# A change to a kernel

A Trainium2 kernel in Tile. Each change is traced through the code before it is run; then its result is given, and at the end why.

## The inputs

The reference program's inputs, by name, type and shape:

~~~text
x: float32 [3327, 512]
adj: int32 [3327, 3327]
L0_gnn_W: float32 [512, 512]
L0_gnn_a: float32 [128]
L0_gnn_gamma: float32 [512]
L0_gnn_beta: float32 [512]
L1_gnn_W_self: float32 [512, 512]
L1_gnn_b_self: float32 [512]
L1_gnn_W_nb: float32 [512, 512]
L1_gnn_b_nb: float32 [512]
L1_gnn_W_comb: float32 [1024, 512]
L1_gnn_b_comb: float32 [512]
L2_gnn_W: float32 [8, 512, 64]
L2_gnn_a1: float32 [8, 64]
L2_gnn_a2: float32 [8, 64]
L3_gnn_W: float32 [8, 512, 64]
L3_gnn_a: float32 [8, 128]
~~~

## The kernel

This version passes the check below. Parts that the changes do not touch are left out, as marked.

~~~python
from contextlib import ExitStack
from itertools import zip_longest
import concourse.bass as bass
import concourse.tile as tile
from concourse import mybir
from concourse.masks import make_identity
from concourse._compat import with_exitstack
F32 = mybir.dt.float32
BF16 = mybir.dt.bfloat16
I32 = mybir.dt.int32
I8 = mybir.dt.int8
U8 = mybir.dt.uint8
U16 = mybir.dt.uint16
AF = mybir.ActivationFunctionType
ALU = mybir.AluOpType
ET = mybir.EngineType
AX = mybir.AxisListType
PSUM = bass.MemoryType.PSUM
DRAM = bass.MemoryType.DRAM
P = 128
H = 8
F = 64
D = H * F
KC = D // P
BANK = 512
ALPHA = 0.2
EPS = 1e-5
OFF = -128.0
NONE = -1.0e30
NQ = 4
RANGE = 7
GB = 64
CAPS = (22, 15, 13, 12, 11, 10, 9, 9, 9) + 4 * (8,) + 6 * (7,) + 11 * (6,) + 21 * (5,) + (4,)
HALF = 64
BATCH = 4
WB = 16
LNB = 5
ROW = H * (F + 1) + H
UNIT = 3
SUNIT = 2
SROWS = 8
SAHEAD = 2
SMALL = 53.0
SHIFT = 20.0
GATS = (("L0_gnn_W", "L0_a_i", "L0_a_j"), ("L2_gnn_W", "L2_gnn_a1", "L2_gnn_a2"), ("L3_gnn_W", "L3_a_i", "L3_a_j"))
@with_exitstack
def general(ctx: ExitStack, tc: tile.TileContext, t: dict, out: bass.AP):
    nc = tc.nc
    N = out.shape[0]
    NP = t["x"].shape[0]
    NB = NP // P
    QW = NP // NQ
    def used(c):
        return min(P, N - c * P)
    n_ranges = -(-NB // RANGE)
    ranges, at = [], 0
# ... lines 57 to 60 left out
    dram = ctx.enter_context(tc.tile_pool(name="dram", bufs=1, space=DRAM))
    const = ctx.enter_context(tc.tile_pool(name="const", bufs=1))
    x1 = dram.tile([NP, D], F32, name="x1")
    x2 = dram.tile([NP, D], F32, name="x2")
    x3 = dram.tile([NP, D], F32, name="x3")
    bias_dram = dram.tile([NP, NP], BF16, name="bias_dram")
    recip_dram = dram.tile([1, NP], F32, name="recip_dram")
    ident = const.tile([P, P], F32, name="ident")
    make_identity(nc, ident)
    ones = const.tile([P, P], F32, name="ones")
    nc.vector.memset(ones, 1.0)
    ones_bf = const.tile([P, P], BF16, name="ones_bf")
    nc.vector.memset(ones_bf, 1.0)
    eps_t = const.tile([P, 1], F32, name="eps_t")
    nc.vector.memset(eps_t, EPS)
    maskT = const.tile([P, NB, NP], I8, name="maskT")
    with tc.tile_pool(name="setup", bufs=2) as sp, tc.tile_pool(name="setup1", bufs=1) as s1, tc.tile_pool(
        name="deg_ps", bufs=1, space=PSUM
    ) as dps:
        nbk = -(-NP // BANK)
        deg_ps = dps.tile([P, nbk, BANK], F32, name="deg_ps")
        for c in range(NB):
            a = sp.tile([P, NP], I32, name="adjT_i", tag="adjT_i")
            nc.sync.dma_start(a, t["adjT"][c * P : (c + 1) * P, :])
            m = sp.tile([P, NP], BF16, name="mask_bf", tag="mask_bf")
# ... lines 86 to 92 left out
        deg = s1.tile([P, NP], F32, name="deg")
# ... lines 94 to 96 left out
        alone = s1.tile([P, NP], BF16, name="alone")
# ... lines 98 to 100 left out
        rec = s1.tile([1, NP], F32, name="rec")
# ... lines 102 to 106 left out
    def normed(pool, xin, c):
        xt = pool.tile([P, D], F32, name="ln_x", tag="ln_x", bufs=3)
        nc.sync.dma_start(xt, xin[c * P : (c + 1) * P, :])
        st = pool.tile([P, nc.vector.BN_STATS_DIM], F32, name="ln_st", tag="ln_st", bufs=3)
        nc.vector.bn_stats(st, xt)
        mv = pool.tile([P, nc.vector.BN_AGGR_DIM], F32, name="ln_mv", tag="ln_mv", bufs=3)
        nc.vector.bn_aggr(mv, st)
        rs = pool.tile([P, 1], F32, name="ln_rs", tag="ln_rs", bufs=3)
        nc.scalar.activation(rs, mv[:, 1:2], AF.Sqrt, bias=eps_t)
        nc.vector.reciprocal(rs, rs)
        nc.vector.tensor_scalar(xt, xt, mv[:, 0:1], rs, ALU.subtract, ALU.mult)
        return xt
    def gat(layer, xin, W, a_i, a_j, finish):
        with ExitStack() as lx:
            keep = lx.enter_context(tc.tile_pool(name=f"keep{layer}", bufs=1))
            ldram = lx.enter_context(tc.tile_pool(name=f"ldram{layer}", bufs=1, space=DRAM))
            d_dram = ldram.tile([H, NP], F32, name=f"d_dram{layer}")
            uv_dram = ldram.tile([2 * H, NP], F32, name=f"uv_dram{layer}")
            V = keep.tile([P, NB, H, F + 1], F32, name=f"V{layer}")
            nc.gpsimd.memset(V[:, :, :, F : F + 1], 1.0)
            sd = keep.tile([P, 2 * H, NB], F32, name=f"sd{layer}")
            d02 = keep.tile([P, H, NB], F32, name=f"d02{layer}")
            uv = keep.tile([P, 2 * H, NB], F32, name=f"uv{layer}")
            def to_rows(pool, psum, src, k, dst):
                flat = src.rearrange("p r c -> p (r c)")
                rows = dst.rearrange("r (c p) -> (r c) p", p=P)
                for s in range(0, k * NB, P):
                    n = min(P, k * NB - s)
                    ps = psum.tile([P, BANK], F32, name="tr_ps", tag="tr_ps")
                    nc.tensor.transpose(ps[:n, :P], flat[:, s : s + n], ident)
                    sb = pool.tile([P, P], F32, name="tr_sb", tag="tr_sb", bufs=2)
                    nc.vector.tensor_copy(sb[:n, :], ps[:n, :P])
                    nc.sync.dma_start(rows[s : s + n, :], sb[:n, :])
            with tc.tile_pool(name=f"proj{layer}", bufs=1) as pp, tc.tile_pool(
                name=f"proj_ps{layer}", bufs=2, space=PSUM
            ) as pps:
                Wt = pp.tile([P, KC, D], F32, name="Wt")
                nc.sync.dma_start(Wt, W.rearrange("(kc p) o -> p kc o", p=P))
                WA = pp.tile([P, KC, 2 * H], F32, name="WA")
                for k, a in enumerate((a_i, a_j)):
                    ab = pp.tile([P, D], F32, name="a_bc", tag="a_bc", bufs=2)
                    nc.sync.dma_start(ab, a.partition_broadcast(P))
                    for kc in range(KC):
                        pr = pp.tile([P, D], F32, name="wa_pr", tag="wa_pr", bufs=2)
# ... lines 151 to 154 left out
                for c in range(NB):
                    xt = normed(pp, xin, c)
                    tp = pps.tile([P, KC, P], F32, name="h_ps", tag="h_ps")
                    for kc in range(KC):
                        nc.tensor.transpose(tp[:, kc, :], xt[:, kc * P : (kc + 1) * P], ident)
                    hT = pp.tile([P, KC, P], F32, name="hT", tag="hT", bufs=2)
                    nc.scalar.activation(hT, tp, AF.Relu)
                    wh = pps.tile([P, D], F32, name="wh_ps", tag="wh_ps")
                    sp_ = pps.tile([P, BANK], F32, name="sd_ps", tag="sd_ps")
# ... lines 164 to 173 left out
            with tc.tile_pool(name=f"mx{layer}", bufs=2) as mp, tc.tile_pool(
                name=f"mx_ps{layer}", bufs=2, space=PSUM
            ) as mps:
                part = mp.tile([P, H, NB, NQ], F32, name="part", tag="part", bufs=1)
                for q in range(NQ):
                    q0 = q * QW
                    rows = []
                    for h in range(H):
                        dr = mp.tile([P, QW], F32, name="d_row", tag="d_row", bufs=H + 2)
                        nc.sync.dma_start(dr, d_dram[h, q0 : q0 + QW].partition_broadcast(P))
                        rows.append(dr)
                    for c in range(NB):
                        mb = mp.tile([P, QW], BF16, name="mb", tag="mb", bufs=3)
                        if layer == 0:
                            a = mp.tile([P, QW], I32, name="adj_i", tag="adj_i", bufs=2)
# ... lines 189 to 193 left out
                        for h in range(H):
                            junk = mp.tile([P, QW], BF16, name="junk", tag="junk", bufs=2)
# ... lines 196 to 198 left out
                m = mp.tile([P, H, NB], F32, name="m", tag="m", bufs=1)
# ... lines 200 to 206 left out
            with tc.tile_pool(name=f"att{layer}", bufs=2) as ap, tc.tile_pool(
                name=f"acc_ps{layer}", bufs=2, space=PSUM
            ) as aps, tc.tile_pool(name=f"ot_ps{layer}", bufs=2, space=PSUM) as ops:
                for r0, nb in ranges:
# ... lines 211 to 213 left out
                    hp = ap.tile([P, RANGE, D], F32, name="hp", tag="hp", bufs=1)
                    for h in range(H):
                        ur = ap.tile([P, RANGE * P], F32, name="u_row", tag="u_row")
                        nc.sync.dma_start(ur[:, :w], uv_dram[h, i0 : i0 + w].partition_broadcast(P))
                        vr = ap.tile([P, RANGE * P], F32, name="v_row", tag="v_row")
                        nc.sync.dma_start(vr[:, :w], uv_dram[H + h, i0 : i0 + w].partition_broadcast(P))
                        acc = aps.tile([P, 2, BANK], F32, name="acc", tag="acc")
                        for c in range(NB):
                            e = ap.tile([P, RANGE * P], F32, name="e", tag="e", bufs=3)
# ... lines 223 to 227 left out
                            pe = ap.tile([P, RANGE * P], F32, name="pe", tag="pe", bufs=2)
# ... lines 229 to 238 left out
                        oT = ap.tile([F + 1, RANGE * P], F32, name="oT", tag="oT", bufs=1)
                        for b in range(ns):
                            nc.scalar.copy(oT[:, b * sw : (b + 1) * sw], acc[: F + 1, b, :sw])
                        tp = ops.tile([P, RANGE, F + 1], F32, name="ot_ps", tag="ot_ps")
# ... lines 243 to 246 left out
                        rd = ap.tile([P, RANGE, 1], F32, name="rd", tag="rd")
# ... lines 248 to 255 left out
    def elu_into(xin, dst):
        def finish(r0, nb, hp, pool):
            for b in range(nb):
                c = r0 + b
                k = used(c) if dst is out else P
                xr = pool.tile([P, D], F32, name="fin_x", tag="fin_x")
                nc.sync.dma_start(xr, xin[c * P : (c + 1) * P, :])
                ng = pool.tile([P, D], F32, name="fin_e", tag="fin_e")
# ... lines 264 to 270 left out
    hp_dram = dram.tile([NP, D], F32, name="hp_dram")
    def spill(r0, nb, hp, pool):
        nc.sync.dma_start(
            hp_dram[r0 * P : (r0 + nb) * P, :].rearrange("(b p) o -> p b o", p=P), hp[:, :nb, :]
        )
    gat(0, t["x"], t["L0_gnn_W"], t["L0_a_i"], t["L0_a_j"], spill)
    with tc.tile_pool(name="bn", bufs=1) as bp, tc.tile_pool(name="bn_ps", bufs=1, space=PSUM) as bps:
        y = bp.tile([P, NB, D], F32, name="bn_y")
        for c in range(NB):
            nc.sync.dma_start(y[:, c, :], hp_dram[c * P : (c + 1) * P, :])
        gam = bp.tile([P, D], F32, name="gam")
        nc.sync.dma_start(gam, t["L0_gnn_gamma"].partition_broadcast(P))
        bet = bp.tile([P, D], F32, name="bet")
        nc.sync.dma_start(bet, t["L0_gnn_beta"].partition_broadcast(P))
        mean_ps = bps.tile([P, D], F32, name="mean_ps")
# ... lines 286 to 288 left out
        mean = bp.tile([P, D], F32, name="bn_mean")
        nc.vector.tensor_scalar_mul(mean, mean_ps, 1.0 / N)
        var_ps = bps.tile([P, D], F32, name="var_ps")
        for c in range(NB):
            k = used(c)
            nc.vector.tensor_tensor(y[:, c, :], y[:, c, :], mean, ALU.subtract)
            sq = bp.tile([P, D], F32, name="bn_sq", tag="bn_sq", bufs=2)
            nc.scalar.activation(sq, y[:, c, :], AF.Square)
            nc.tensor.matmul(var_ps, ones[:k, :], sq[:k, :], start=(c == 0), stop=(c == NB - 1))
        sc = bp.tile([P, D], F32, name="bn_sc")
        nc.scalar.activation(sc, var_ps, AF.Sqrt, bias=eps_t, scale=1.0 / N)
        nc.vector.reciprocal(sc, sc)
        nc.vector.tensor_tensor(sc, sc, gam, ALU.mult)
        for c in range(NB):
            xr = bp.tile([P, D], F32, name="bn_x", tag="bn_x", bufs=3)
# ... lines 304 to 308 left out
    G = 2
    GW = G * P
    JH = 2
    with ExitStack() as sx:
        hh_pool = sx.enter_context(tc.tile_pool(name="sage_h", bufs=1))
        hh = hh_pool.tile([P, NB, D], F32, name="sage_h")
        with tc.tile_pool(name="sage_ln", bufs=1) as lp:
# ... lines 316 to 318 left out
        gp = sx.enter_context(tc.tile_pool(name="sage", bufs=1))
        ags = sx.enter_context(tc.tile_pool(name="sage_agg", bufs=1, space=PSUM))
        gps = sx.enter_context(tc.tile_pool(name="sage_ps", bufs=2, space=PSUM))
        Ws = gp.tile([P, KC, D], F32, name="Ws")
        nc.sync.dma_start(Ws, t["L1_gnn_W_self"].rearrange("(kc p) o -> p kc o", p=P))
        Wn = gp.tile([P, KC, D], F32, name="Wn")
        nc.sync.dma_start(Wn, t["L1_gnn_W_nb"].rearrange("(kc p) o -> p kc o", p=P))
        Wc = gp.tile([P, 2 * KC, D], F32, name="Wc")
        nc.sync.dma_start(Wc, t["L1_gnn_W_comb"].rearrange("(kc p) o -> p kc o", p=P))
        bsn = gp.tile([P, 2, KC], F32, name="bsn")
# ... lines 329 to 331 left out
        bc = gp.tile([P, D], F32, name="bc")
        nc.sync.dma_start(bc, t["L1_gnn_b_comb"].partition_broadcast(P))
        for g0 in range(0, NB, G):
            nb = min(G, NB - g0)
            i0, w = g0 * P, nb * P
            agg = ags.tile([P, KC, BANK], F32, name="agg", tag="agg")
            for j0 in range(0, NB, JH):
                nj = min(JH, NB - j0)
                mf = gp.tile([P, JH, GW], F32, name="mf", tag="mf", bufs=2)
# ... lines 341 to 354 left out
            rr = gp.tile([P, GW], F32, name="rr", tag="rr", bufs=2)
            nc.sync.dma_start(rr[:, :w], recip_dram[0, i0 : i0 + w].partition_broadcast(P))
            aggT = gp.tile([P, KC, GW], F32, name="aggT", tag="aggT")
            for kc in range(KC):
                nc.vector.tensor_tensor(aggT[:, kc, :w], agg[:, kc, :w], rr[:, :w], ALU.mult)
            hT = gp.tile([P, KC, GW], F32, name="sage_hT", tag="sage_hT")
            for b in range(nb):
                tp = gps.tile([P, KC, P], F32, name="sage_tp", tag="sage_tp")
# ... lines 363 to 365 left out
            comb = gp.tile([P, 2, KC, GW], F32, name="comb", tag="comb")
            for k, (Wx, src) in enumerate(((Ws, hT), (Wn, aggT))):
                for fc in range(KC):
                    ps = gps.tile([P, BANK], F32, name="sage_f", tag="sage_tp")
# ... lines 370 to 378 left out
            for b in range(nb):
                c = g0 + b
                xr = gp.tile([P, D], F32, name="sage_x", tag="sage_x", bufs=2)
                nc.sync.dma_start(xr, x1[c * P : (c + 1) * P, :])
                ps = gps.tile([P, D], F32, name="sage_o", tag="sage_o")
# ... lines 384 to 392 left out
                o = gp.tile([P, D], F32, name="sage_out", tag="sage_out", bufs=1)
# ... lines 394 to 398 left out
def products(ctx, tc, t):
    nc = tc.nc
    pool = ctx.enter_context(tc.tile_pool(name="wa", bufs=1))
    WA = pool.tile([P, 3, KC, 2 * H], F32, name="WA")
    ok = pool.tile([1, 1], I32, name="ok")
    with tc.tile_pool(name="wa1", bufs=1) as wp, tc.tile_pool(name="wa_ps", bufs=1, space=PSUM) as wps:
        ones = wp.tile([P, P], F32, name="wa_ones")
        nc.vector.memset(ones, 1.0)
        sq = wp.tile([P, 3, KC, 2, H], F32, name="wa_sq")
        for l, (wn, ai, aj) in enumerate(GATS):
            Wt = wp.tile([P, KC, D], F32, name="wa_w", tag="wa_w", bufs=2)
            nc.sync.dma_start(Wt, t[wn].rearrange("(kc p) o -> p kc o", p=P))
            for k, an in enumerate((ai, aj)):
                ab = wp.tile([P, D], F32, name="wa_bc", tag="wa_bc", bufs=2)
                nc.sync.dma_start(ab, t[an].partition_broadcast(P))
                for kc in range(KC):
                    pr = wp.tile([P, D], F32, name="wa_pr", tag="wa_pr", bufs=2)
# ... lines 416 to 424 left out
        ps = wps.tile([P, 3, 2 * H], F32, name="wa_n")
# ... lines 426 to 434 left out
        m = wp.tile([1, 1], F32, name="wa_m")
# ... lines 436 to 439 left out
    def __init__(self, NP):
        self.G = NP // GB
        assert len(CAPS) == self.G
        self.first, self.n = [], 0
        for cap in CAPS:
            self.first.append(self.n)
            self.n += cap
        self.runs = []
        for g, cap in enumerate(CAPS):
            if self.runs and self.runs[-1][2] == cap:
                self.runs[-1][1] += 1
            else:
                self.runs.append([g, 1, cap])
    def batches(self, g, most):
        cap = CAPS[g]
        n = -(-cap // most)
        at = self.first[g]
        for b in range(n):
            w = cap // n + (b < cap % n)
            yield at, w
            at += w
def constants(ctx, tc, N):
    nc = tc.nc
    const = ctx.enter_context(tc.tile_pool(name="fconst", bufs=1))
    c = {}
    c["ident"] = ident = const.tile([P, P], F32, name="fident")
    make_identity(nc, ident)
    c["ones"] = ones = const.tile([P, P], F32, name="fones")
    nc.vector.memset(ones, 1.0)
    c["eps"] = eps_t = const.tile([P, 1], F32, name="feps")
    nc.vector.memset(eps_t, EPS)
    c["down"] = down = const.tile([P, 1], F32, name="fdown")
    nc.vector.memset(down, -SHIFT)
    c["less"] = less = const.tile([P, 1], F32, name="fless")
    nc.vector.memset(less, -1.0)
    c["real"] = real = const.tile([P, 1], F32, name="freal")
    nc.gpsimd.iota(real, pattern=[[0, 1]], base=0, channel_multiplier=1, allow_small_or_imprecise_dtypes=True)
    nc.vector.tensor_scalar(real, real, float((N - 1) % P), None, ALU.is_le)
    c["pow"] = pw = const.tile([P, WB], F32, name="fpow")
    pi = const.tile([P, WB], I32, name="fpow_i")
# ... lines 480 to 484 left out
    c["bit"] = bit = const.tile([P, WB], U16, name="fbit")
# ... lines 486 to 488 left out
class Projection:
    last, pb = "wh_ps", 1
    def __init__(self, tc, cs, N, wl, xin, W, WA, table, r_dram, pool, psum, hb=2):
        self.__dict__.update(locals())
        nc = tc.nc
        self.Wt = pool.tile([P, KC, D], F32, name="fWt")
        nc.sync.dma_start(self.Wt, W.rearrange("(kc p) o -> p kc o", p=P))
        self.NB = xin.shape[0] // P
        self.hs = pool.tile([P, self.NB, KC], F32, name="hs")
        self.norms = Norms(tc, cs, pool, psum, xin, hb)
    def block(self, c):
        nc, pp, pps, WA, wl = self.tc.nc, self.pool, self.psum, self.WA, self.wl
        hT = self.norms.block(c, self.hs)
        wh = pps.tile([P, D], F32, name="wh_ps", tag="wh_ps", bufs=1)
        sd = pps.tile([P, BANK], F32, name="sd_ps", tag="sd_ps", bufs=1)
        for kc in range(KC):
            nc.tensor.matmul(sd[:, :H], hT[:, kc, :], WA[:, wl, kc, H:], start=(kc == 0), stop=(kc == KC - 1))
        for kc in range(KC):
            nc.tensor.matmul(sd[:H, P : 2 * P], WA[:, wl, kc, :H], hT[:, kc, :], start=(kc == 0), stop=(kc == KC - 1))
        for kc in range(KC):
            nc.tensor.matmul(wh, hT[:, kc, :], self.Wt[:, kc, :], start=(kc == 0), stop=(kc == KC - 1))
        row = pp.tile([P, ROW], F32, name="v_row", tag="v_row", bufs=3)
        V = row[:, : H * (F + 1)].rearrange("p (h f) -> p h f", f=F + 1)
        nc.scalar.activation(V[:, :, F : F + 1], sd[:, :H].rearrange("p (h o) -> p h o", o=1), AF.Exp)
        nc.scalar.activation(row[:, H * (F + 1) :], sd[:, :H], AF.Exp, scale=-0.8, bias=self.cs["down"])
        rr = pp.tile([H, P], F32, name="r_row", tag="r_row", bufs=2)
        nc.vector.tensor_scalar(rr, sd[:H, P : 2 * P], -SMALL, SMALL, ALU.max, ALU.min)
        nc.scalar.activation(rr, rr, AF.Exp, scale=0.8, bias=self.cs["down"][:H])
        n = P // GB
        nc.sync.dma_start(
            self.r_dram[c * n : (c + 1) * n, :, :].rearrange("g h i -> h g i"), rr.rearrange("h (g i) -> h g i", i=GB)
# ... lines 520 to 523 left out
    def end(self):
        nc, pp = self.tc.nc, self.pool
        hm = pp.tile([P, KC], F32, name="hm")
        nc.vector.tensor_reduce(hm, self.hs.rearrange("p c k -> p k c"), AX.X, ALU.add)
        mp = self.psum.tile([P, D], F32, name="mean_ps", tag=self.last, bufs=self.pb)
        for kc in range(KC):
            nc.tensor.matmul(mp[0:1, :], hm[:, kc : kc + 1], self.Wt[:, kc, :], start=(kc == 0), stop=(kc == KC - 1))
        mean = pp.tile([1, D], F32, name="mean")
# ... lines 532 to 536 left out
def rsqrt(nc, pool, cs, v, scale=1.0, bufs=3):
    n = v.shape[1]
    y = pool.tile([P, n], F32, name="rs_y", tag=f"rs_y{n}", bufs=bufs)
    g = pool.tile([P, n], F32, name="rs_g", tag=f"rs_g{n}", bufs=bufs)
    nc.scalar.activation(g, v, AF.Ln, scale=scale, bias=cs["eps"])
    nc.scalar.activation(y, g, AF.Exp, scale=-0.5)
    def step():
        h = pool.tile([P, n], F32, name="rs_h", tag=f"rs_h{n}", bufs=bufs)
        nc.vector.tensor_scalar(h, v, -0.5 * scale, -0.5 * EPS, ALU.mult, ALU.add)
        if n == 1:
            nc.vector.tensor_scalar(g, y, y, h, ALU.mult, ALU.mult)
        else:
            nc.vector.tensor_tensor(g, y, y, ALU.mult)
            nc.vector.tensor_tensor(g, g, h, ALU.mult)
        nc.vector.scalar_tensor_tensor(y, g, 1.5, y, ALU.add, ALU.mult)
        return y
    return step
class Following:
    def __init__(self, tc, cs, N, wl, W, WA, table, r_dram, pool, psum, pb=1):
        self.__dict__.update(locals())
        nc = tc.nc
        self.NB = table.shape[0] // P
        self.Wt = pool.tile([P, KC, D], F32, name=f"fWt{wl}")
        nc.sync.dma_start(self.Wt, W.rearrange("(kc p) o -> p kc o", p=P))
        self.hs = pool.tile([P, self.NB, KC], F32, name=f"hs{wl}")
        self.early, self.ready = [], []
    def begin(self, c, xt):
        self.early.append(self.norm(c, xt))
    def tick(self):
        if self.ready and next(self.ready[0], None) is None:
            self.ready.pop(0)
        for g in list(self.early):
            hx = next(g)
            if hx is not None:
                self.early.remove(g)
                self.ready.append(self.rest(*hx))
    def drain(self):
        while self.early or self.ready:
            self.tick()
        self.end()
    last = "p_ps"
    end = Projection.end
    def norm(self, c, xt):
        nc, pp, cs = self.tc.nc, self.pool, self.cs
        junk = pp.tile([P, D], F32, name="ln_j", tag="ln_j", bufs=1)
        st = pp.tile([P, 4], F32, name="ln_s", tag="ln_s", bufs=3)
        nc.scalar.activation(junk, xt, AF.Identity, accum_out=st[:, 0:1])
        nc.scalar.mul(st[:, 1:2], st[:, 0:1], -1.0 / D)
        nc.scalar.activation(junk, xt, AF.Square, bias=st[:, 1:2], accum_out=st[:, 2:3])
        step = rsqrt(nc, pp, cs, st[:, 2:3], 1.0 / D)
        yield
        y = step()
        if c == self.NB - 1:
            nc.vector.tensor_tensor(y, y, cs["real"], ALU.mult)
        yield
        hx = pp.tile([P, D], F32, name="ln_h", tag="ln_h", bufs=3)
        nc.scalar.mul(st[:, 3:4], st[:, 1:2], y)
        nc.scalar.activation(hx, xt, AF.Identity, scale=y, bias=st[:, 3:4])
        yield c, hx
    def rest(self, c, hx):
        nc, pp, WA, wl = self.tc.nc, self.pool, self.WA, self.wl
        tp = self.psum.tile([P, KC, P], F32, name="p_ps", tag="p_ps", bufs=self.pb)
        for kc in range(KC):
            nc.tensor.transpose(tp[:, kc, :], hx[:, kc * P : (kc + 1) * P], self.cs["ident"])
        hT = pp.tile([P, KC, P], F32, name="hT", tag="hT", bufs=2)
        for kc in range(KC):
            nc.scalar.activation(hT[:, kc, :], tp[:, kc, :], AF.Relu, accum_out=self.hs[:, c, kc : kc + 1])
        yield True
        sd = self.psum.tile([P, BANK], F32, name="p_sd", tag="p_ps", bufs=self.pb)
        for kc in range(KC):
            nc.tensor.matmul(sd[:, :H], hT[:, kc, :], WA[:, wl, kc, H:], start=(kc == 0), stop=(kc == KC - 1))
        for kc in range(KC):
            nc.tensor.matmul(sd[:H, P : 2 * P], WA[:, wl, kc, :H], hT[:, kc, :], start=(kc == 0), stop=(kc == KC - 1))
        row = pp.tile([P, ROW], F32, name="v_row", tag="v_row", bufs=2)
        V = row[:, : H * (F + 1)].rearrange("p (h f) -> p h f", f=F + 1)
        nc.scalar.activation(V[:, :, F : F + 1], sd[:, :H].rearrange("p (h o) -> p h o", o=1), AF.Exp)
        nc.scalar.activation(row[:, H * (F + 1) :], sd[:, :H], AF.Exp, scale=-0.8, bias=self.cs["down"])
        rr = pp.tile([H, P], F32, name="r_row", tag="r_row", bufs=2)
        nc.scalar.copy(rr, sd[:H, P : 2 * P])
        yield True
        nc.vector.tensor_scalar(rr, rr, -SMALL, SMALL, ALU.max, ALU.min)
        wh = self.psum.tile([P, D], F32, name="p_wh", tag="p_ps", bufs=self.pb)
        for kc in range(KC):
            nc.tensor.matmul(wh, hT[:, kc, :], self.Wt[:, kc, :], start=(kc == 0), stop=(kc == KC - 1))
        yield True
        nc.scalar.activation(rr, rr, AF.Exp, scale=0.8, bias=self.cs["down"][:H])
        n = P // GB
        nc.sync.dma_start(
            self.r_dram[c * n : (c + 1) * n, :, :].rearrange("g h i -> h g i"), rr.rearrange("h (g i) -> h g i", i=GB)
        )
# ... lines 627 to 629 left out
        yield None
class Norms:
    def __init__(self, tc, cs, pool, psum, xin, hb):
        self.__dict__.update(locals())
        self.NB = xin.shape[0] // P
        self.have = {}
    def prepare(self, c0):
# ... lines 637 to 639 left out
        mv = pool.tile([P, LNB, nc.vector.BN_AGGR_DIM], F32, name="ln_mv", tag="ln_mv", bufs=2)
        ng = pool.tile([P, LNB, 1], F32, name="ln_ng", tag="ln_ng", bufs=2)
        for k in range(n):
            c = c0 + k
            xt = pool.tile([P, D], F32, name="ln_x", tag="ln_x", bufs=LNB + 3)
            nc.sync.dma_start(xt, self.xin[c * P : (c + 1) * P, :])
            st = pool.tile([P, nc.vector.BN_STATS_DIM], F32, name="ln_st", tag="ln_st", bufs=3)
# ... lines 647 to 655 left out
    def block(self, c, hs):
# ... lines 657 to 659 left out
        xt, rs, ng = self.have.pop(c)
        nc.scalar.activation(xt, xt, AF.Identity, scale=rs, bias=ng)
        tp = self.psum.tile([P, KC, P], F32, name="h_ps", tag="h_ps", bufs=self.hb)
        for kc in range(KC):
            nc.tensor.transpose(tp[:, kc, :], xt[:, kc * P : (kc + 1) * P], self.cs["ident"])
        hT = pool.tile([P, KC, P], F32, name="hT", tag="hT", bufs=2)
        for kc in range(KC):
# ... lines 667 to 669 left out
def lists(ctx, tc, t, ls, cs, N, ok, table, proj, idx, rdeg):
    nc = tc.nc
    NP = t["adj"].shape[0]
    NB = NP // P
    G, NCH = ls.G, ls.n
# ... lines 675 to 677 left out
    KH = W2 // P
    NT = -(-NCH // P)
    NW = P // WB
    PG = P // GB
    ident = cs["ident"]
    dram = ctx.enter_context(tc.tile_pool(name="lists_dram", bufs=1, space=DRAM))
    la = dram.tile([NT * P, P], F32, name="list_a")
    lb = dram.tile([NT * P, P], F32, name="list_b")
    with tc.tile_pool(name="lset", bufs=1) as lp:
        rev = lp.tile([P, P], F32, name="rev")
        ri = lp.tile([P, P], I32, name="rev_i")
        nc.gpsimd.iota(ri, pattern=[[1, P]], base=1 - P, channel_multiplier=1)
        nc.vector.tensor_scalar(rev, ri, 0.0, None, ALU.is_equal)
        mir = lp.tile([P, NT * P], F32, name="mir")
# ... lines 692 to 701 left out
        wi = lp.tile([P, NW], I32, name="wsel_i")
        wsel = lp.tile([P, NW], BF16, name="wsel")
        pw = lp.tile([P, 1], F32, name="wsel_p")
        nc.vector.tensor_reduce(pw, cs["pow"], AX.X, ALU.add)
        nc.gpsimd.iota(wi, pattern=[[-WB, NW]], base=0, channel_multiplier=1)
        lo = lp.tile([P, NW], F32, name="wsel_lo")
        hi = lp.tile([P, NW], F32, name="wsel_hi")
# ... lines 709 to 712 left out
        pos = lp.tile([rows, W2], F32, name="pos")
        nc.gpsimd.iota(pos, pattern=[[1 << bits, W2]], base=1 << bits, channel_multiplier=0, allow_small_or_imprecise_dtypes=True)
        one = lp.tile([rows, W2], F32, name="one")
        nc.gpsimd.memset(one, 1.0)
        half = lp.tile([rows, 1], F32, name="half")
        nc.vector.memset(half, 0.0)
        nc.vector.memset(half[HALF:, :], 1.0)
        none = lp.tile([rows, W2], F32, name="none")
        at = lp.tile([rows, W2], I32, name="at")
        with tc.tile_pool(name="lset0", bufs=1) as ap:
            act = ap.tile([P, NB, G], F32, name="act")
            words = ap.tile([P, NB, NB, NW], U16, name="words")
            with tc.tile_pool(name="lset_ps", bufs=2, space=PSUM) as lps:
                for c in range(NB):
                    a = ap.tile([P, NP], I32, name="adj_i", tag="adj_i", bufs=3)
                    nc.sync.dma_start(a, t["adj"][c * P : (c + 1) * P, :])
                    m = ap.tile([P, NP], BF16, name="adj_b", tag="adj_b", bufs=2)
                    nc.vector.tensor_scalar(m, a, 0.0, None, ALU.is_gt)
                    junk = ap.tile([P, NP], BF16, name="adj_s", tag="adj_s", bufs=1)
                    nc.scalar.activation(junk, m, AF.Copy, accum_out=rdeg[:, c : c + 1])
                    nc.vector.tensor_scalar(m[:, N : N + 1], rdeg[:, c : c + 1], 0.0, None, ALU.is_equal)
                    ps = lps.tile([P, NB, NW], F32, name="words_ps", tag="words_ps")
# ... lines 735 to 752 left out
            with tc.tile_pool(name="cnt_ps", bufs=1, space=PSUM) as lps:
                cnt = lps.tile([rows, KH * P], F32, name="cnt")
# ... lines 755 to 763 left out
        shift = lp.tile([rows, W2], F32, name="shift")
        nc.vector.tensor_tensor_scan(shift, one, none, 0.0, ALU.mult, ALU.add)
        had = lp.tile([rows, 1], F32, name="had")
# ... lines 767 to 769 left out
        bit = lp.tile([rows, W2], I32, name="bit")
        mov = lp.tile([rows, W2], I32, name="mov")
# ... lines 772 to 782 left out
        zero = lp.tile([P, P], F32, name="zero")
        nc.gpsimd.memset(zero, 0.0)
        ra = lp.tile([P, NT, P], F32, name="rows_a")
        rb = lp.tile([P, NT, P], F32, name="rows_b")
# ... lines 787 to 801 left out
        with tc.tile_pool(name="lset2_ps", bufs=2, space=PSUM) as lps:
            slots = lp.tile([P, NT * P], F32, name="slots")
            per = lp.tile([P, NT, NT * P], F32, name="perm")
            for q in range(NT):
                nc.vector.tensor_scalar(per[:, q, :], mir, float(q * P), None, ALU.is_equal)
            tb = lp.tile([P, NT * P], F32, name="tb")
            assert NT * P <= BANK
            pa = lps.tile([P, BANK], F32, name="pa", tag="pa")
# ... lines 810 to 812 left out
            pb = lps.tile([P, BANK], F32, name="pb", tag="pb")
# ... lines 814 to 818 left out
            nv = lp.tile([P, NCH], F32, name="nv")
# ... lines 820 to 822 left out
            hp_ = lps.tile([1, rows], F32, name="had_ps", tag="pa")
            nc.tensor.matmul(hp_, had, ident[:rows, :rows], start=True, stop=True)
            hr = lp.tile([1, rows], F32, name="had_row")
            nc.vector.tensor_copy(hr, hp_)
            nc.vector.tensor_tensor(hr[:, :G], hr[:, :G], hr[:, HALF:], ALU.add)
            capr = lp.tile([1, G], F32, name="cap_row")
# ... lines 829 to 831 left out
            over = lp.tile([1, 1], F32, name="over")
            nc.vector.tensor_reduce(over, hr[:, :G], AX.X, ALU.max)
            fit = lp.tile([1, 1], I32, name="fit")
# ... lines 835 to 837 left out
def sparse(ctx: ExitStack, tc: tile.TileContext, t: dict, out: bass.AP, WA, ls, cs, idx, rdeg, first):
    nc = tc.nc
    N = out.shape[0]
    NP = t["x"].shape[0]
    NB = NP // P
    NCH = ls.n
    PG = P // GB
    def used(c):
        return min(P, N - c * P)
    dram = ctx.enter_context(tc.tile_pool(name="fdram", bufs=1, space=DRAM))
    x1 = dram.tile([NP, D], F32, name="fx1")
    x2 = dram.tile([NP, D], F32, name="fx2")
    x3 = dram.tile([NP, D], F32, name="fx3")
    keep = ctx.enter_context(tc.tile_pool(name="fkeep", bufs=1))
    ones = cs["ones"]
    eps_t = cs["eps"]
    mask = keep.tile([P, NCH, GB], U8, name="mask")
    def gather(dst, src, k):
        nc.gpsimd.indirect_dma_start(
            out=dst, out_offset=None, in_=src[:, :], in_offset=bass.IndirectOffsetOnAxis(ap=idx[:, k : k + 1], axis=0)
        )
    def attend(layer, table, r_dram, finish, tick=lambda: None, home=None):
# ... lines 860 to 866 left out
        with tc.tile_pool(name=f"fatt{layer}", bufs=2) as ap, tc.tile_pool(
            name=f"facc_ps{layer}", bufs=2, space=PSUM
        ) as aps, tc.manual_schedule(engines={ET.PE, ET.DVE, ET.Activation}):
            rows, rrs, rbs, accs, ends = {}, {}, {}, {}, []
            def fetch(g):
                if g < ls.G:
                    rr = ap.tile([1, H * GB], F32, name="r_one", tag="r_one", bufs=3)
                    nc.sync.dma_start(rr, r_dram[g : g + 1, :, :].rearrange("g h i -> g (h i)"))
                    rrs[g] = rr
            def spread(g):
                if g < ls.G:
                    rb = aps.tile([P, H * GB], F32, name="r_bc", tag="r_bc", bufs=2)
                    nc.tensor.matmul(rb, ones[0:1, :], rrs.pop(g), start=True, stop=True)
                    rbs[g] = rb.rearrange("p (h i) -> p h i", i=GB)
            def ending(g, hps={}):
                b, u = divmod(g, PG)
                if u == 0:
                    hps[b] = home[:, b, :] if home is not None else None
                    if home is None:
                        hp_ = ap.tile([P, D], F32, name="fhp", tag="hp", bufs=3)
                        hps[b] = hp_
                hp, o0 = hps[b], u * GB
                fin = finish(b, hp, ap)
                if u == PG - 1:
                    next(fin)
                yield
                sm = ap.tile([P, sw], F32, name="sums", tag="sums", bufs=4)
                nc.scalar.copy(sm, accs.pop(g)[:, :sw])
                sm = sm.rearrange("p (q x) -> p q x", x=F + 1)
                yield
                rd = ap.tile([P, hq, 1], F32, name="rd", tag="rd", bufs=4)
                nc.vector.reciprocal(rd, sm[:, :, F : F + 1])
                yield
                for v in range(PG):
                    mine = slice(v * GB, (v + 1) * GB)
                    for q in range(hq):
                        h = q * PG + v
                        nc.scalar.mul(hp[o0 : o0 + GB, h * F : (h + 1) * F], sm[mine, q, 0:F], rd[mine, q, :])
                yield
                if u == PG - 1:
                    del hps[b]
                    yield from fin
            def later():
                for e in list(ends):
                    if next(e, 0) == 0:
                        ends.remove(e)
                tick()
# ... lines 914 to 916 left out
            def load(i):
# ... lines 918 to 920 left out
                gi = ap.tile([P, UNIT, width], I32, name="rows", tag="rows", bufs=6)
# ... lines 922 to 924 left out
                if layer == 0:
                    nw = GB // WB
                    on = ap.tile([P, UNIT, nw, WB], U16, name="on", tag="on")
# ... lines 928 to 935 left out
            for i, (g, k0, n, begins, stops) in enumerate(units):
# ... lines 937 to 939 left out
                mx = aps.tile([P, UNIT, H, GB], F32, name="mx", tag="mx", bufs=1)
# ... lines 941 to 946 left out
                wt = ap.tile([P, UNIT, H, GB], F32, name="wgt", tag="wgt", bufs=3)
# ... lines 948 to 950 left out
                if begins:
                    fetch(g + 2)
                    acc = aps.tile([P, BANK], F32, name="facc", tag="acc")
# ... lines 954 to 971 left out
    def following(lx, layer, wl, W, pb=1):
        table = dram.tile([NP, ROW], I32, name=f"table{layer}")
        r_dram = dram.tile([ls.G, H, GB], F32, name=f"r_dram{layer}")
        pp = lx.enter_context(tc.tile_pool(name=f"fproj{layer}", bufs=1))
        pps = lx.enter_context(tc.tile_pool(name=f"fproj_ps{layer}", bufs=1, space=PSUM))
        return Following(tc, cs, N, wl, W, WA, table, r_dram, pp, pps, pb)
    def elu_into(xin, dst, then=lambda c, xt: None):
        def finish(c, hp, pool):
            k = used(c) if dst is out else P
            xr = pool.tile([P, D], F32, name="fin_x", tag="fin_x", bufs=4)
            nc.sync.dma_start(xr, xin[c * P : (c + 1) * P, :])
            ex = pool.tile([P, D], F32, name="fin_e", tag="fin_e", bufs=2)
# ... lines 984 to 992 left out
    wx_dram = dram.tile([2, KC, P, D], F32, name="wx_dram")
    h_dram = dram.tile([NP, D], F32, name="h_dram")
    with ExitStack() as mx:
        mid = mx.enter_context(tc.tile_pool(name="fmid", bufs=1))
        y = mid.tile([P, NB, D], F32, name="bn_y")
        bias = mid.tile([P, D], F32, name="sage_b")
        gam = mid.tile([P, D], F32, name="gam")
        bet = mid.tile([P, D], F32, name="bet")
        whole = []
        def beside(wp, wps):
# ... lines 1003 to 1005 left out
            for k, (wn, bn) in enumerate((("L1_WsT", "L1_gnn_b_self"), ("L1_WnT", "L1_gnn_b_nb"))):
                Wc = wp.tile([P, KC, D], F32, name="fWc", tag="fWc", bufs=1)
                nc.sync.dma_start(Wc, t["L1_gnn_W_comb"][k * D : (k + 1) * D, :].rearrange("(kc p) o -> p kc o", p=P))
                bcol = wp.tile([P, KC, 1], F32, name="b_col", tag="b_col", bufs=1)
# ... lines 1010 to 1012 left out
                b_bc = wp.tile([P, KC, P], F32, name="b_bc", tag="b_bc", bufs=1)
                nc.scalar.copy(b_bc, bcol.to_broadcast([P, KC, P]))
                ps = wps.tile([P, D], F32, name="fb_ps", tag="beside", bufs=1)
# ... lines 1016 to 1019 left out
                for fc in range(KC):
                    WT = wp.tile([P, KC, P], F32, name="fWT", tag="fWT", bufs=2)
                    nc.sync.dma_start(WT, t[wn][:, fc * P : (fc + 1) * P].rearrange("(kc p) o -> p kc o", p=P))
                    yield
                    ps = wps.tile([P, D], F32, name="fwx_ps", tag="beside", bufs=1)
# ... lines 1025 to 1027 left out
                    w = wp.tile([P, D], F32, name="fwx", tag="fwx", bufs=1)
                    nc.scalar.copy(w, ps)
                    nc.sync.dma_start(wx_dram[k, fc, :, :], w)
            mean_ps = wps.tile([P, D], F32, name="bmean_ps", tag="beside", bufs=1)
# ... lines 1032 to 1038 left out
        mean = mid.tile([P, D], F32, name="bn_mean")
        with tc.tile_pool(name="beside", bufs=1) as wp, tc.tile_pool(name="beside_ps", bufs=1, space=PSUM) as wps:
            bg = beside(wp, wps)
            def done(c, hp, pool):
                yield
                whole.append(c)
                yield
# ... lines 1046 to 1048 left out
        Wx = mid.tile([P, 2, KC, D], F32, name="fWx")
        nc.sync.dma_start(Wx, wx_dram.rearrange("k kc p o -> p k kc o"))
        proj = following(mx, 2, 1, t["L2_gnn_W"], 2)
        gp = mx.enter_context(tc.tile_pool(name="fsage", bufs=2))
        gps = mx.enter_context(tc.tile_pool(name="fsage_ps", bufs=2, space=PSUM))
        two = [P, 2, D]
        with tc.tile_pool(name="fbn", bufs=1) as bp:
            var_ps = gps.tile([P, D], F32, name="var_ps", tag="n_ps")
            for c in range(0, NB, 2):
                d = bp.tile(two, F32, name="bn_d", tag="bn_d", bufs=2)
# ... lines 1059 to 1063 left out
            var = bp.tile([P, D], F32, name="bn_var")
# ... lines 1065 to 1068 left out
        with tc.tile_pool(name="fln", bufs=1) as bp:
            def normed(c):
                xr = bp.tile(two, F32, name="bn_x", tag="bn_x", bufs=3)
# ... lines 1072 to 1077 left out
                mv = bp.tile([P, 2, nc.vector.BN_AGGR_DIM], F32, name="ln_mv", tag="ln_mv", bufs=3)
                for i in range(2):
                    st = bp.tile([P, nc.vector.BN_STATS_DIM], F32, name="ln_st", tag="ln_st", bufs=3)
# ... lines 1081 to 1085 left out
                ng = bp.tile([P, 2, 1], F32, name="ln_ng", tag="ln_ng", bufs=3)
# ... lines 1087 to 1090 left out
            def own(c):
                tp = gps.tile([P, KC, P], F32, name="h_ps", tag="a_ps")
                for kc in range(KC):
                    nc.tensor.transpose(tp[:, kc, :], y[:, c, kc * P : (kc + 1) * P], cs["ident"])
                hT = bp.tile([P, KC, P], F32, name="hT", tag="hT", bufs=2)
                nc.scalar.copy(hT, tp)
                ps = gps.tile([P, D], F32, name="s_ps", tag="n_ps")
                for kc in range(KC):
                    nc.tensor.matmul(ps, hT[:, kc, :], Wx[:, 0, kc, :], start=(kc == 0), stop=(kc == KC - 1))
                nc.vector.tensor_tensor(y[:, c, :], ps, bias, ALU.add)
# ... lines 1101 to 1108 left out
        def ending(b, acc):
            ag = gp.tile([P, D], F32, name="s_ag", tag="s_ag")
            nc.scalar.mul(ag, acc, rdeg[:, b : b + 1])
            yield
            tp = gps.tile([P, KC, P], F32, name="a_ps", tag="a_ps")
            for kc in range(KC):
                nc.tensor.transpose(tp[:, kc, :], ag[:, kc * P : (kc + 1) * P], cs["ident"])
            aT = gp.tile([P, KC, P], F32, name="aT", tag="aT")
            nc.scalar.copy(aT, tp)
            yield
            ps = gps.tile([P, D], F32, name="n_ps", tag="n_ps")
            for kc in range(KC):
                nc.tensor.matmul(ps, aT[:, kc, :], Wx[:, 1, kc, :], start=(kc == 0), stop=(kc == KC - 1))
            xr = gp.tile([P, D], F32, name="fsage_x", tag="sage_x", bufs=3)
            nc.sync.dma_start(xr, x1[b * P : (b + 1) * P, :])
            yield
            o = gp.tile([P, D], F32, name="s_o", tag="s_o", bufs=3)
            nc.vector.tensor_tensor(o, ps, y[:, b, :], ALU.add)
            nc.vector.scalar_tensor_tensor(o, o, 0.0, xr, ALU.max, ALU.add)
            nc.sync.dma_start(x2[b * P : (b + 1) * P, :], o)
            proj.begin(b, o)
        def tick():
            for e in list(ends):
                if next(e, 0) == 0:
                    ends.remove(e)
            proj.tick()
# ... lines 1135 to 1139 left out
        def load(i):
# ... lines 1141 to 1143 left out
            for u, kn in enumerate(parts[i][1]):
                if kn is not None:
                    k0, n = kn
                    zt = gp.tile([P, SUNIT, D], F32, name="z_rows", tag="z_rows", bufs=SROWS)
                    mf = gp.tile([P, SUNIT, GB], F32, name="z_mask", tag="z_mask", bufs=SROWS)
# ... lines 1149 to 1155 left out
        for i, (b, _, begins, stops) in enumerate(parts):
            load(i + SAHEAD)
            if begins:
                acc = gps.tile([P, D], F32, name="sage_acc", tag="sage_acc")
# ... lines 1160 to 1178 left out
def gnn_stack(tc: tile.TileContext, t: dict, out: bass.AP):
    with ExitStack() as ctx:
        tc.nc.scalar.preload_act_table_set("natural_log_exp_and_others")
        WA, ok = products(ctx, tc, t)
        N, NP = out.shape[0], t["x"].shape[0]
        ls = Lists(NP)
        cs = constants(ctx, tc, N)
        kp = ctx.enter_context(tc.tile_pool(name="first", bufs=1))
        ldram = ctx.enter_context(tc.tile_pool(name="first_dram", bufs=1, space=DRAM))
        table = ldram.tile([NP, ROW + NP // WB // 2], I32, name="table0")
        r_dram = ldram.tile([ls.G, H, GB], F32, name="r_dram0")
        idx = kp.tile([P, ls.n], I32, name="idx")
        rdeg = kp.tile([P, NP // P], F32, name="rdeg")
        with tc.tile_pool(name="fproj0", bufs=1) as pp, tc.tile_pool(name="fproj_ps0", bufs=1, space=PSUM) as pps:
# ... lines 1193 to 1199 left out
def kernel(**inputs):
# ... lines 1201 to 1206 left out
    def padded(a, shape):
        b = np.zeros(shape, a.dtype)
        b[tuple(slice(0, s) for s in a.shape)] = a
        return b
    def by_head(a):
        return np.ascontiguousarray(np.broadcast_to(a, (H, F))).reshape(D)
# ... lines 1213 to 1243 left out
    for k, a in laid.items():
        arrays[f"in_{k}"] = a
        t[k] = nc.dram_tensor(f"in_{k}", a.shape, mybir.dt.from_np(a.dtype), kind="ExternalInput").ap()
    out = nc.dram_tensor("out", (n, D), F32, kind="ExternalOutput").ap()
# ... lines 1248 to 1252 left out
~~~

## The check

Each version is built for the chip and then run in the instruction-level simulator with its race detector on. The run must end, and the outputs must be finite and agree with the reference within bounds. A version can fail by a data race, a semaphore race, a deadlock, NaN or inf, wrong values, a read of memory that it has not written, or a refusal by the build. The simulator fills memory that was never written with NaN and refuses most reads of bytes that still belong to an earlier tile. Tile gives a tile its slot at its first write; tiles of one tag take their slots in the order in which the code first writes them, while other ready work may be reordered; a deadlock over slots is found when the kernel is built. The race detector takes semaphore waits and drains, with what follows from them, as order. Queue order serves between TensorE's matmuls and transposes, except in the row-tile case below; on another engine it does not order a compute instruction's write after an earlier compute instruction's read, whatever the distance. It also counts as data races, when nothing orders them, two engines on one PSUM bank and 32-partition quadrant, reads included; two matmuls from different row tiles of one tiling mode into one bank and quadrant; and two Pool instructions in which different Q7 cores both read or both write the same 16 partitions, the cores being counted from each operand's start partition. A wait on an engine's compute instruction covers its earlier compute instructions. Most reads of SBUF or PSUM bytes last written under another tensor's name are refused, padding included.

## Change 1, to the kernel above

~~~diff
--- before.py
+++ after.py
@@ -7,6 +7,7 @@
 from concourse._compat import with_exitstack
 F32 = mybir.dt.float32
 BF16 = mybir.dt.bfloat16
+F32R = mybir.dt.float32r
 I32 = mybir.dt.int32
 I8 = mybir.dt.int8
 U8 = mybir.dt.uint8
@@ -502,21 +503,24 @@
         wh = pps.tile([P, D], F32, name="wh_ps", tag="wh_ps", bufs=1)
         sd = pps.tile([P, BANK], F32, name="sd_ps", tag="sd_ps", bufs=1)
         for kc in range(KC):
-            nc.tensor.matmul(sd[:, :H], hT[:, kc, :], WA[:, wl, kc, H:], start=(kc == 0), stop=(kc == KC - 1))
-        for kc in range(KC):
-            nc.tensor.matmul(sd[:H, P : 2 * P], WA[:, wl, kc, :H], hT[:, kc, :], start=(kc == 0), stop=(kc == KC - 1))
+            nc.tensor.matmul(sd[:, : 2 * H], hT[:, kc, :], WA[:, wl, kc, :], start=(kc == 0), stop=(kc == KC - 1))
         for kc in range(KC):
             nc.tensor.matmul(wh, hT[:, kc, :], self.Wt[:, kc, :], start=(kc == 0), stop=(kc == KC - 1))
         row = pp.tile([P, ROW], F32, name="v_row", tag="v_row", bufs=3)
         V = row[:, : H * (F + 1)].rearrange("p (h f) -> p h f", f=F + 1)
-        nc.scalar.activation(V[:, :, F : F + 1], sd[:, :H].rearrange("p (h o) -> p h o", o=1), AF.Exp)
-        nc.scalar.activation(row[:, H * (F + 1) :], sd[:, :H], AF.Exp, scale=-0.8, bias=self.cs["down"])
-        rr = pp.tile([H, P], F32, name="r_row", tag="r_row", bufs=2)
-        nc.vector.tensor_scalar(rr, sd[:H, P : 2 * P], -SMALL, SMALL, ALU.max, ALU.min)
-        nc.scalar.activation(rr, rr, AF.Exp, scale=0.8, bias=self.cs["down"][:H])
+        d = sd[:, H : 2 * H]
+        nc.scalar.activation(V[:, :, F : F + 1], d.rearrange("p (h o) -> p h o", o=1), AF.Exp)
+        nc.scalar.activation(row[:, H * (F + 1) :], d, AF.Exp, scale=-0.8, bias=self.cs["down"])
+        sf = pp.tile([P, H], F32, name="s_col", tag="s_col", bufs=2)
+        nc.vector.tensor_scalar(sf, sd[:, :H], -SMALL, SMALL, ALU.max, ALU.min)
+        rs = halves(nc, pp, self.cs, sf)
+        nc.tensor.transpose(sd[: 2 * H, P : 2 * P], rs(), self.cs["ident"])
+        rr = pp.tile([2 * H, P], F32, name="r_row", tag="r_row", bufs=2)
+        nc.scalar.copy(rr, sd[: 2 * H, P : 2 * P])
         n = P // GB
         nc.sync.dma_start(
-            self.r_dram[c * n : (c + 1) * n, :, :].rearrange("g h i -> h g i"), rr.rearrange("h (g i) -> h g i", i=GB)
+            self.r_dram[c * n : (c + 1) * n, :, :, :].rearrange("g t h i -> (t h) g i"),
+            rr.rearrange("h (g i) -> h g i", i=GB),
         )
         for h in range(H):
             nc.scalar.mul(V[:, h, 0:F], wh[:, h * F : (h + 1) * F], V[:, h, F : F + 1])
@@ -551,6 +555,15 @@
         nc.vector.scalar_tensor_tensor(y, g, 1.5, y, ALU.add, ALU.mult)
         return y
     return step
+def halves(nc, pool, cs, sf):
+    rf = pool.tile([P, H], F32, name="r_full", tag="r_full", bufs=2)
+    rs = pool.tile([P, 2, H], F32, name="r_half", tag="r_half", bufs=2)
+    nc.scalar.activation(rf, sf, AF.Exp, scale=0.8, bias=cs["down"])
+    nc.scalar.copy(rs.bitcast(F32R)[:, 0, :], rf)
+    def other():
+        nc.vector.tensor_tensor(rs.bitcast(F32R)[:, 1, :], rf, rs[:, 0, :], ALU.subtract)
+        return rs.rearrange("p t h -> p (t h)")
+    return other
 class Following:
     def __init__(self, tc, cs, N, wl, W, WA, table, r_dram, pool, psum, pb=1):
         self.__dict__.update(locals())
@@ -563,7 +576,7 @@
     def begin(self, c, xt):
         self.early.append(self.norm(c, xt))
     def tick(self):
-        if self.ready and next(self.ready[0], None) is None:
+        while self.ready and next(self.ready[0]) is None:
             self.ready.pop(0)
         for g in list(self.early):
             hx = next(g)
@@ -604,29 +617,35 @@
         yield True
         sd = self.psum.tile([P, BANK], F32, name="p_sd", tag="p_ps", bufs=self.pb)
         for kc in range(KC):
-            nc.tensor.matmul(sd[:, :H], hT[:, kc, :], WA[:, wl, kc, H:], start=(kc == 0), stop=(kc == KC - 1))
-        for kc in range(KC):
-            nc.tensor.matmul(sd[:H, P : 2 * P], WA[:, wl, kc, :H], hT[:, kc, :], start=(kc == 0), stop=(kc == KC - 1))
+            nc.tensor.matmul(sd[:, : 2 * H], hT[:, kc, :], WA[:, wl, kc, :], start=(kc == 0), stop=(kc == KC - 1))
         row = pp.tile([P, ROW], F32, name="v_row", tag="v_row", bufs=2)
         V = row[:, : H * (F + 1)].rearrange("p (h f) -> p h f", f=F + 1)
-        nc.scalar.activation(V[:, :, F : F + 1], sd[:, :H].rearrange("p (h o) -> p h o", o=1), AF.Exp)
-        nc.scalar.activation(row[:, H * (F + 1) :], sd[:, :H], AF.Exp, scale=-0.8, bias=self.cs["down"])
-        rr = pp.tile([H, P], F32, name="r_row", tag="r_row", bufs=2)
-        nc.scalar.copy(rr, sd[:H, P : 2 * P])
+        d = sd[:, H : 2 * H]
+        nc.scalar.activation(V[:, :, F : F + 1], d.rearrange("p (h o) -> p h o", o=1), AF.Exp)
+        nc.scalar.activation(row[:, H * (F + 1) :], d, AF.Exp, scale=-0.8, bias=self.cs["down"])
+        sf = pp.tile([P, H], F32, name="s_col", tag="s_col", bufs=2)
+        nc.scalar.copy(sf, sd[:, :H])
         yield True
-        nc.vector.tensor_scalar(rr, rr, -SMALL, SMALL, ALU.max, ALU.min)
+        nc.vector.tensor_scalar(sf, sf, -SMALL, SMALL, ALU.max, ALU.min)
         wh = self.psum.tile([P, D], F32, name="p_wh", tag="p_ps", bufs=self.pb)
         for kc in range(KC):
             nc.tensor.matmul(wh, hT[:, kc, :], self.Wt[:, kc, :], start=(kc == 0), stop=(kc == KC - 1))
         yield True
-        nc.scalar.activation(rr, rr, AF.Exp, scale=0.8, bias=self.cs["down"][:H])
-        n = P // GB
-        nc.sync.dma_start(
-            self.r_dram[c * n : (c + 1) * n, :, :].rearrange("g h i -> h g i"), rr.rearrange("h (g i) -> h g i", i=GB)
-        )
+        rs = halves(nc, pp, self.cs, sf)
         for h in range(H):
             nc.scalar.mul(V[:, h, 0:F], wh[:, h * F : (h + 1) * F], V[:, h, F : F + 1])
         nc.sync.dma_start(self.table[c * P : (c + 1) * P, :ROW], row.bitcast(I32))
+        yield True
+        tr = self.psum.tile([2 * H, P], F32, name="p_tr", tag="p_ps", bufs=self.pb)
+        nc.tensor.transpose(tr, rs(), self.cs["ident"])
+        yield True
+        rr = pp.tile([2 * H, P], F32, name="r_row", tag="r_row", bufs=2)
+        nc.scalar.copy(rr, tr)
+        n = P // GB
+        nc.sync.dma_start(
+            self.r_dram[c * n : (c + 1) * n, :, :, :].rearrange("g t h i -> (t h) g i"),
+            rr.rearrange("h (g i) -> h g i", i=GB),
+        )
         yield None
 class Norms:
     def __init__(self, tc, cs, pool, psum, xin, hb):
@@ -870,13 +889,13 @@
             rows, rrs, rbs, accs, ends = {}, {}, {}, {}, []
             def fetch(g):
                 if g < ls.G:
-                    rr = ap.tile([1, H * GB], F32, name="r_one", tag="r_one", bufs=3)
-                    nc.sync.dma_start(rr, r_dram[g : g + 1, :, :].rearrange("g h i -> g (h i)"))
+                    rr = ap.tile([2, H * GB], F32, name="r_two", tag="r_two", bufs=3)
+                    nc.sync.dma_start(rr, r_dram[g, :, :, :].rearrange("t h i -> t (h i)"))
                     rrs[g] = rr
             def spread(g):
                 if g < ls.G:
                     rb = aps.tile([P, H * GB], F32, name="r_bc", tag="r_bc", bufs=2)
-                    nc.tensor.matmul(rb, ones[0:1, :], rrs.pop(g), start=True, stop=True)
+                    nc.tensor.matmul(rb, ones[0:2, :].bitcast(F32R), rrs.pop(g).bitcast(F32R), start=True, stop=True)
                     rbs[g] = rb.rearrange("p (h i) -> p h i", i=GB)
             def ending(g, hps={}):
                 b, u = divmod(g, PG)
@@ -971,7 +990,7 @@
                 later()
     def following(lx, layer, wl, W, pb=1):
         table = dram.tile([NP, ROW], I32, name=f"table{layer}")
-        r_dram = dram.tile([ls.G, H, GB], F32, name=f"r_dram{layer}")
+        r_dram = dram.tile([ls.G, 2, H, GB], F32, name=f"r_dram{layer}")
         pp = lx.enter_context(tc.tile_pool(name=f"fproj{layer}", bufs=1))
         pps = lx.enter_context(tc.tile_pool(name=f"fproj_ps{layer}", bufs=1, space=PSUM))
         return Following(tc, cs, N, wl, W, WA, table, r_dram, pp, pps, pb)
@@ -1186,7 +1205,7 @@
         kp = ctx.enter_context(tc.tile_pool(name="first", bufs=1))
         ldram = ctx.enter_context(tc.tile_pool(name="first_dram", bufs=1, space=DRAM))
         table = ldram.tile([NP, ROW + NP // WB // 2], I32, name="table0")
-        r_dram = ldram.tile([ls.G, H, GB], F32, name="r_dram0")
+        r_dram = ldram.tile([ls.G, 2, H, GB], F32, name="r_dram0")
         idx = kp.tile([P, ls.n], I32, name="idx")
         rdeg = kp.tile([P, NP // P], F32, name="rdeg")
         with tc.tile_pool(name="fproj0", bufs=1) as pp, tc.tile_pool(name="fproj_ps0", bufs=1, space=PSUM) as pps:
~~~

### Trace

1. The hunks in order.
   - Constants: `F32R` is added.
   - `Projection.block`: one 2H-column product goes into `sd[:, : 2 * H]`. `d` is columns H to 2H, `s_col` is new, and `halves` and a transpose into `sd[: 2 * H, P : 2 * P]` are added. `r_row` becomes [16, 128].
   - `halves`: new tiles `r_full` [P, 8] and `r_half` [P, 2, 8], bufs=2.
   - `Following.tick`: `if` becomes `while`, so a finished block's successor starts in the same tick.
   - `Following.rest`: the same product, plus a fourth `p_ps` tile `p_tr` and two more yields.
   - `attend`: `r_two` [2, 512] replaces `r_one`; `spread` multiplies K=2 in float32r.
   - `r_dram` gets a dimension of 2, in `following` and in `gnn_stack`.

2. Columns of `sd`. The old code took `WA[:, wl, kc, H:]` into `sd[:, :H]` for both `AF.Exp` calls, and `WA[..., :H]` for the r row. The new `sd[:, : 2 * H]` puts the first half in columns 0–7 and the second in 8–15. `d = sd[:, H : 2 * H]` is therefore the old operand and `sd[:, :H]` is the old r operand transposed. The values match.

3. Does the transpose into columns 128–255 of the same bank damage the sums in columns 0–15? It clears has_written bits but not data, and the group in columns 0–15 has already stopped. Nothing accumulates there later. The cross-engine accesses to the bank belong to one tile, so Tile adds waits. `rr` reads exactly partitions 0–15, columns 128–255, which the transpose writes.

4. `halves`. `rf` is written before it is read. `rs[:, 0, :]` is written by the ScalarE copy, and `other()` writes `rs[:, 1, :]` before returning the view. All 16 columns are written under one name, and first half plus remainder restores `rf` to nearly full precision. The DVE instruction has two SBUF inputs, both starting at partition 0. This is sound. The transpose has a float32 input and a float32 output, which is legal.

5. DRAM layout. The write view `"g t h i -> (t h) g i"` covers rows t*8+h, matching the `"p t h -> p (t h)"` columns. For c=0, n=2 it writes g=0,1; for c=25 it writes g=50,51. `fetch` reads `r_dram[g]` as [2, 512], and both rows are written. `ones[0:2, :]` summed over K=2 gives first plus second, broadcast to 128 partitions. The output is 512 fp32, one bank. Does the build accept float32r views of operands that a memset and a DMA wrote as float32? The Trainium skill does not say, so this stays a residual risk.

6. `tick` with `while`. `rest` gives True five times, then None. None pops it before StopIteration can arise, then the next generator takes its first step and returns True, so the loop ends. A block therefore occupies ticks 1–5, and its last step shares tick 6 with the next block's first step. The service period is 5 ticks. Before, it was True, True, True, None: 4 ticks.

7. Is 5 too slow for the rate at which blocks arrive? `later()` calls `tick()`. Take one call per unit (the exact lines of the unit loop and the unit list are left out), with units of at most `UNIT = 3` chunks as `batches` cuts them. Units per cap: 22→8, 15→5, 13→5, 12/11/10→4, 9/8/7→3, 6/5/4→2. A block has `PG` = 2 groups. There are 52 groups, 26 blocks.
   - b0: 13; b1: 9; b2: 8; b3–b8: 6 each; b9 (7, 6): 5.
   - b10–b14 (6, 6): 4; b15–b24 (5, 5): 4; b25 (5, 4): 4.
   
   The last sixteen blocks arrive every 4 ticks. The old service of 4 matched this exactly. The new service of 5 falls behind by one tick per block.

8. What bounds the backlog? `hx = pp.tile([P, D], F32, name="ln_h", tag="ln_h", bufs=3)` is written by ScalarE in the third step of `norm`, and its last reader is the PE transpose in the first step of `rest`. Let T be the tick in which hx of b9 is written. Up to b9 the spacing is at least 5, so b9 starts its `rest` at T+1. For k ≥ 0, hx of b(9+k) is written at T+4k and `rest` of b(9+k) starts at T+1+5k. The write of b(9+k) needs the slot of b(6+k), whose transposes are issued at T+1+5(k-3).
   - k=3: released at T+1, written at T+12. Fine.
   - k=8: released at T+26, written at T+32. Fine.
   - k=14: released at T+56, written at T+56. `tick` serves `ready` before `early`, so it just fits.
   - k=15 (b24): released at T+61, written at T+60. The write is one tick too early.
   - k=16 (b25): released at T+66, written at T+64.

9. Is a write placed before its slot's last reader fatal? In `attend` the order of all three engines is fixed by `tc.manual_schedule(engines={ET.PE, ET.DVE, ET.Activation})`. On ScalarE, hx of b24 stands at tick T+60 and waits for the PE transposes of b21. At T+61 the tick first runs the last step of b20, `nc.scalar.copy(rr, tr)`, on ScalarE behind the stuck write. Then comes b21's `tp = self.psum.tile(... tag="p_ps", bufs=self.pb)`. With the default `pb=1`, `tp` needs the slot of `p_tr`, released only by that copy. The cycle is: hx(b24) → transposes(b21) → release of `p_tr`(b20) → copy(b20) → hx(b24) by ScalarE order. No order of the other work opens it.

10. Where does this apply? It applies to a `Following` fed by `elu_into(..., then=...)` and ticked inside `attend`, which is the projection for the last attention layer. Its creation line is left out; the signatures default to `pb=1`. Even with `pb=2`, some work between those ticks might still depend on ScalarE work behind the stuck write; this is not traced.

11. The sage section also ticks a `Following`, with `pb=2`. Its blocks have ceil(cap/2) parts: 11 for b0, 3 for each of b10–b25. No `manual_schedule` is printed around it, so the PE transposes of the older block can be scheduled while the hx write waits for its slot. Ownership follows code order per tag, and no tag of `rest` needs a later hx. That part closes without a cycle, on the printed lines.

12. Other tags in `Following`. The `p_ps` sequence tp, sd, wh, tr is strictly serial because only `ready[0]` advances. Each reader is issued no later than the step that takes the next tile: `sf` is copied before wh, and wh is read by the `mul` loop before tr. `s_col`, `r_full`, `r_half` and `r_row` have bufs=2 with one block active at a time. `v_row` keeps two slots, and its store is issued before the next block. No cycle lies there. SBUF growth is small.

13. Weighing. Values, layout, coverage and PSUM accesses hold. The fault met first is the slot cycle on `ln_h` near b24 in the second attention pass, certain on every schedule if ticks come once per unit, and found when the kernel is built. It rests on a margin of one tick and on the left-out loop lines. The float32r operand question is the second risk. The forecast is a deadlock.

Verdict before the run: it deadlocks (chance of passing: 32 in 100).

### Result

The version deadlocked.

~~~text
DeadlockException: Deadlock detected!
Tile p_ps_20986 (needed by I-20987, InstMatmult from kernel.py::613) is waiting for a slot of tag 'p_ps' (without tag= or offset=, a tile's tag is its name) of pool 'fproj_ps3' (bufs=1); all of that tag's slots are held by p_tr_20975.
Tile ln_h_20978 (needed by I-20980, InstActivation from kernel.py::607) is waiting for a slot of tag 'ln_h' (without tag= or offset=, a tile's tag is its name) of pool 'fproj3' (bufs=3); all of that tag's slots are held by ln_h_20459, ln_h_20687, ln_h_20884.
If the tiles on a line above must be live at the same time, raise bufs= for their tag or give some of them another tag.
  line 1267, in kernel: with tile.TileContext(nc) as tc:
~~~

## Trying a fix

Steps 8 and 9 found it: `ln_h_20978` is the stuck hx write, `p_tr_20975` awaits its copy behind that write, and `p_ps_20986` is the next `tp`. The fourth `yield True` after wh's step makes service five ticks; removing one restores four without another `ln_h` slot.

~~~diff
--- before.py
+++ after.py
@@ -639,5 +639,4 @@
         tr = self.psum.tile([2 * H, P], F32, name="p_tr", tag="p_ps", bufs=self.pb)
         nc.tensor.transpose(tr, rs(), self.cs["ident"])
-        yield True
         rr = pp.tile([2 * H, P], F32, name="r_row", tag="r_row", bufs=2)
         nc.scalar.copy(rr, tr)
~~~

`rest` now gives True four times, then None, and `while` starts the next block in that tick. Service is four ticks again, so each `ln_h` slot is freed as in the passing kernel. The copy of `tr` precedes the next `tp`, so one `p_ps` slot suffices. No space is added. What remains is chiefly the float32r product: the deadlock came before any run could test its operands or its values. Chance of passing: 77 in 100.

The patched version passed the check.

The pass confirms that dropping one pause ends the deadlock in the build and the simulator; the patched version was not run on a chip. The patch cures the fault and gives up only the tick between transpose and copy. "The fourth `yield True` after wh's step" is wrong: the removed yield is the fifth of `rest`, the second after wh's. `bufs=3` on `ln_h` is another place, not tested.

## Why change 1 failed

The deciding rule is that a slot wait under a fixed engine order also holds everything issued later on that engine. It comes from the message and from `tc.manual_schedule(engines={ET.PE, ET.DVE, ET.Activation})`. Before the change, `rest` had four steps, which kept up with a block every 4 ticks, so the older transposes always stood ahead of the `hx` write that reuses their slot.

On a chip. The build stops while the instructions are being ordered, so no program exists and nothing reaches a chip.

The trace in hindsight. The forecast was right. Steps 6 to 9 decided it: service in 5 ticks against blocks every 4, then the cycle under the fixed order. The pool in the message confirms step 10's projection and default `pb`.

The sums of steps 7 and 8 recount correctly, but rest on the left-out unit loop. The ids in the message follow the order that step 9 gives for b24. They lie so close together that they suggest the tail after the last unit, and they do not name the block.

Step 10's "even with `pb=2`" is a guess, not run. The pass settles the float32r doubt of step 5 for the check. Step 11's finding for the sage section agrees with the message, which names only the pools of layer 3. The patched version does not test it with five ticks of service, because its `rest` takes four there too.

To carry over. When a change adds a yield to a generator advanced once per tick under a fixed engine order, compare its new step count with the shortest interval between arrivals. Then check whether the backlog outgrows the `bufs` of the tile handed to it.
